# Four-layer graph network forward pass over 3125 nodes and 103125 edges

A Trainium2 kernel in raw Bass, and a series of changes to it. Each change is traced through the code, then its result is given.

The kernel sorts the edges into per-node records, and `build` turns them into 25 row blocks of dense adjacency values: GpSimd gathers record windows, VectorE makes one-hot operands, TensorE multiplies them in 11 lots per block and ScalarE evacuates PSUM into `a_row`, `g_row` and `c_row`. While block w is built, the 7 chunks of block w − 1 pass through `chunk`, `positive`, `weigh`, `propagate` and `add`, in the fixed sequences `ORDER` and `VORDER`. SP stores the finished rows to `c16_dram` and `g_dram`. The hand-overs go through semaphores, several of them with a priming count, and most are awaited as a multiple of the block number plus an offset. `product_c` then multiplies the counts with node features for the later layers, on a `narrow` bf16 path with the counts resident in `c16`, or on a `wide` path that streams fp32 blocks.

## The inputs

The reference program's inputs, by name, type and shape:

~~~text
x: float32 [3125, 64]
src: int32 [103125]
dst: int32 [103125]
edge_attr_16: float32 [103125, 16]
edge_weight: float32 [103125]
edge_weight_n2: float32 [103125]
L0_gnn_W: float32 [64, 64]
L0_gnn_b: float32 [64]
L0_gnn_deg_coeff: float32 [2]
L0_gnn_coeff_param: float32 [3]
L0_gnn_scale_param: float32 [1]
L2_gnn_W1: float32 [64, 64]
L2_gnn_b1: float32 [64]
L2_gnn_W2: float32 [64, 64]
L2_gnn_b2: float32 [64]
L3_gnn_W_edge: float32 [16, 1]
L3_gnn_b_edge: float32 [1]
L3_gnn_W_node: float32 [64, 64]
L3_gnn_b_node: float32 [64]
~~~

## The kernel

This version passes the check below. Parts that the changes do not touch are left out, as marked.

~~~python
from contextlib import ExitStack, contextmanager
import concourse.bass as bass
from concourse import mybir
ALU = mybir.AluOpType
ACT = mybir.ActivationFunctionType
AX = mybir.AxisListType
F32 = mybir.dt.float32
BF16 = mybir.dt.bfloat16
I32 = mybir.dt.int32
U16 = mybir.dt.uint16
P = 128
N = 3125
F = 64
EA = 16
E = 103125
NB = 25
NP = NB * P
LAST = N - (NB - 1) * P
T = -(-E // P)
EP = T * P
TAIL = E - (P - 1) * T
SPANS = [(0, 112), (112, 127)]
SLOTS = 64
NJ = 13
FIELDS = 3
CODE = NP
PAD_NODE = 3210
BASE = 58
TQ = T + 2
HALF = 31
LOOPS = T // (2 * HALF)
MAGIC = 12582912.0
COLS = 64
LOT = 6
OH = [(0, 18), (18, 36), (36, 54), (54, 64)]
LOTS = [(o, a, min(a + LOT, OH[o][1])) for o in range(4) for a in range(OH[o][0], OH[o][1], LOT)]
HI = 26
CHUNKS = [(a, min(4, NB - a)) for a in range(0, NB, 4)]
NL, NC = len(LOTS), len(CHUNKS)
GROUPS = [(0, 4), (4, 8), (8, 12), (12, 13)]
# ... lines 41 to 53 left out
    def at(self, n):
        return self.start + n
    def close(self, n):
        Running.sems[self.name] = (self.sem, self.start + n)
class Mem:
# ... lines 59 to 64 left out
    def sb(self, name, shape, dt=F32):
        return self.ctx.enter_context(self.nc.sbuf_tensor(f"{self.name}_{name}", shape, dt))
    def ps(self, name, shape, dt=F32):
        return self.ctx.enter_context(self.nc.psum_tensor(f"{self.name}_{name}", shape, dt))
    def sem(self, name):
        return self.ctx.enter_context(self.nc.semaphore(f"{self.name}_{name}"))
# ... lines 71 to 181 left out
        def _(sp):
            sp.wait_ge(s_zero, 5)
            load(sp, dsti, dst, s_d)
            load(sp, srci, src, s_s)
            for lo, hi in SPANS:
                sp.dma_start(attr[lo:hi, :, :], edge_attr[lo * T:hi * T, :].rearrange("(p t) a -> p t a", t=T)).then_inc(s_a, 16)
            sp.dma_start(attr[P - 1:P, 0:TAIL, :], edge_attr[(P - 1) * T:E, :].rearrange("(p t) a -> p t a", p=1)).then_inc(s_a, 16)
# ... lines 189 to 205 left out
        def _(pool):
            nc.gpsimd.iota(pad[:], [[1, T - TAIL]], base=TAIL, channel_multiplier=T,
                           allow_small_or_imprecise_dtypes=True).then_inc(s_pad, 1)
            search.pool(pool)
        @block.tensor
        def _(pe):
            search.pe(pe)
            nc.tensor.matmul(ps[0:P - 1, 0, 0:1], k["ident"][:, 1:P], df[:, 0:1], start=True, stop=True).then_inc(s_pe, 1)
            pe.wait_ge(s_order, 7)
            nc.tensor.matmul(ps[:, 1, 0:1], k["ones"][:], total[:, 0:1], start=True, stop=True).then_inc(s_pe, 1)
# ... lines 216 to 303 left out
        def _(pe):
            with only_if(pe, flag):
                pe.wait_ge(s_dve, n_cnt[0])
                nc.tensor.matmul(both[:, 0, 0:BASE], k["before"][:], cnt[:], start=True, stop=True)
                nc.tensor.matmul(both[:, 1, 0:BASE], k["ones"][:], cnt[:], start=True, stop=True).then_inc(s_pe, 1)
# ... lines 309 to 321 left out
        def _(dve):
            with only_if(dve, flag):
                def stage(h, t):
                    nc.vector.tensor_copy(at[:, h, :], pos[:, t]).then_inc(s_staged[h], 1)
                    nc.vector.tensor_copy(what[:, h, :, :], rec[:, t, :]).then_inc(s_staged[h], 1)
                for h in range(2):
                    stage(h, slice(h * HALF, (h + 1) * HALF))
                with dve.Fori(1, LOOPS) as i:
                    for h in range(2):
                        dve.wait_ge(s_out[h], i * (16 * HALF))
                        stage(h, bass.ds((2 * i + h) * HALF, HALF))
# ... lines 333 to 352 left out
        def _(sp):
            with only_if(sp, flag):
                sp.dma_start(rec[:, :, :], out[0:EP, :].rearrange("(p t) f -> p t f", p=P)).then_inc(s, 16)
                sp.wait_ge(s, 16)
# ... lines 357 to 362 left out
        def _(dve):
            with only_if(dve, flag):
                node_of(nc, Chain(dve, s_node), rec, node)
                search.dve_lines(dve, node)
                search.dve_starts(dve, st)
        @block.tensor
        def _(pe):
            with only_if(pe, flag):
                search.pe(pe)
        @block.sync
        def _(sp):
            with only_if(sp, flag):
                search.keep(sp)
                sp.wait_ge(search.s_kept, 16)
        @block.gpsimd
        def _(pool):
            with only_if(pool, flag):
                search.pool(pool)
def keep_records(nc, rec, rec_dram, st, st_dram):
    with Mem(nc, "keep") as l:
# ... lines 383 to 386 left out
        def _(dve):
            nc.vector.memset(tile[:, 0:1], float(CODE * PAD_NODE)).then_inc(s_set, 1)
            nc.vector.memset(tile[:, 1:FIELDS], 0.0).then_inc(s_set, 1)
        @block.sync
        def _(sp):
            sp.dma_start(rec_dram[0:EP, :].rearrange("(p t) f -> p t f", p=P), rec[:, :, :]).then_inc(s_out, 16)
            sp.wait_ge(s_set, 2)
            sp.dma_start(rec_dram[EP:EP + P, :], tile[:]).then_inc(s_out, 16)
            view = st_dram.rearrange("(j a h y) -> a h y j", j=NJ, a=2, h=2)
            for a in range(2):
                for h in range(2):
                    sp.dma_start(view[a, h], st[SLOTS * a:SLOTS * a + SLOTS, h:2 * NJ:2],
                                 allow_slow_non_contiguous=True).then_inc(s_out, 16)
            sp.wait_ge(s_out, 96)
def degrees(nc, k, st_dram, deg, table):
    with Mem(nc, "deg") as l:
        lo, mx, top = l.sb("lo", [P, NB]), l.sb("mx", [P, 1]), l.sb("top", [1, 3])
# ... lines 404 to 407 left out
        def _(sp):
            sp.dma_start(lo[:], st_dram[0:NP].rearrange("(c p) -> p c", p=P), allow_slow_non_contiguous=True).then_inc(s_in, 16)
            sp.dma_start(deg[:], st_dram[1:NP + 1].rearrange("(c p) -> p c", p=P), allow_slow_non_contiguous=True).then_inc(s_in, 16)
        @block.vector
        def _(dve):
            c = Chain(dve, s_dve)
            dve.wait_ge(s_in, 32)
            c(nc.vector.tensor_tensor(deg[:], deg[:], lo[:], ALU.subtract))
            c(nc.vector.tensor_reduce(mx[:], deg[:], AX.X, ALU.max))
            dve.wait_ge(s_pe, 1)
            c(nc.vector.tensor_reduce(top[:, 0:1], ps[:], AX.X, ALU.max))
            c(nc.vector.tensor_scalar(top[:, 1:2], top[:, 0:1], SLOTS / 2 - 0.5, 1.0 / SLOTS, ALU.add, ALU.mult))
            c(nc.vector.tensor_scalar(top[:, 2:3], top[:, 1:2], MAGIC, -MAGIC, ALU.add, ALU.add))
            c(nc.vector.tensor_copy(table[0:1, 0:1], top[:, 2:3]))
        @block.tensor
        def _(pe):
            pe.wait_ge(s_dve, 2)
            nc.tensor.transpose(ps[:], mx[:], k["ident"][:]).then_inc(s_pe, 1)
def layer_norm_relu(nc, name, x, h, xc):
    with Mem(nc, name) as l:
# ... lines 428 to 445 left out
        def _(act):
            act.wait_ge(r_dve.sem, r_dve.at(6))
            nc.scalar.activation(std[:], var[:], ACT.Sqrt, bias=eps[:], scale=1.0 / F).then_inc(r_act.sem, 1)
        r_dve.close(8)
        r_act.close(1)
def transpose_nodes(nc, name, k, h, hT):
    with Mem(nc, name) as l:
# ... lines 453 to 457 left out
        def _(pe):
            for i, lot in enumerate(lots):
                if i >= 2:
                    pe.wait_ge(r_cp.sem, r_cp.at(i - 1))
                for j, b in enumerate(lot):
                    ins = nc.tensor.transpose(ps[:, i % 2, P * j:P * j + P], h[:, b, :], k["ident"][:])
                ins.then_inc(r_pe.sem, 1)
        @block.vector
        def _(dve):
            for i, lot in enumerate(lots):
                dve.wait_ge(r_pe.sem, r_pe.at(i + 1))
                w = P * len(lot)
                nc.vector.tensor_copy(hT[:, P * lot[0]:P * lot[0] + w], ps[:, i % 2, 0:w]).then_inc(r_cp.sem, 1)
        r_pe.close(len(lots))
        r_cp.close(len(lots))
def dense_T(nc, name, rows, w, hT, out, bias, relu):
    with Mem(nc, name) as l:
        ps = l.ps("ps", [rows, 2, 512])
# ... lines 476 to 479 left out
        def _(pe):
            for i, (a, n) in enumerate(cuts):
                if i >= 2:
                    pe.wait_ge(r_cp.sem, r_cp.at(i - 1))
                nc.tensor.matmul(ps[:, i % 2, 0:n], w, hT[:, a:a + n], start=True, stop=True).then_inc(r_pe.sem, 1)
        @block.scalar
        def _(act):
            for i, (a, n) in enumerate(cuts):
                act.wait_ge(r_pe.sem, r_pe.at(i + 1))
                nc.scalar.activation(out[:, a:a + n], ps[:, i % 2, 0:n], ACT.Relu if relu else ACT.Identity,
                                     bias=bias).then_inc(r_cp.sem, 1)
        r_pe.close(len(cuts))
        r_cp.close(len(cuts))
def dense(nc, name, hT, w, out, bias, relu=False):
    with Mem(nc, name) as l:
# ... lines 495 to 499 left out
        def _(pe):
            for i, lot in enumerate(lots):
                if i >= 2:
                    pe.wait_ge(r_cp.sem, r_cp.at((i - 1) * (1 + relu)))
                for j, b in enumerate(lot):
                    ins = nc.tensor.matmul(ps[:, i % 2, j, :], hT[:, b * P:b * P + P], w, start=True, stop=True)
                ins.then_inc(r_pe.sem, 1)
        @block.vector
        def _(dve):
            n = 0
            for i, lot in enumerate(lots):
# ... lines 511 to 514 left out
                if relu:
                    n += 2
                    dve.wait_ge(r_cp.sem, r_cp.at(n - 1))
                    nc.vector.tensor_scalar(part, part, 0.0, None, ALU.max).then_inc(r_cp.sem, 1)
        r_pe.close(len(lots))
        r_cp.close(len(lots) * (1 + relu))
def coefficients(nc, coeff_param, scale_param, coef):
    with Mem(nc, "coef") as l:
# ... lines 523 to 527 left out
        def _(sp):
            sp.dma_start(cp[:], coeff_param.rearrange("(a n) -> a n", a=1).to_broadcast([P, 3])).then_inc(s_in, 16)
            sp.dma_start(sp_[:], scale_param.rearrange("(a n) -> a n", a=1).to_broadcast([P, 1])).then_inc(s_in, 16)
# ... lines 531 to 559 left out
        def _(act):
            act.wait_ge(s_dve, 3)
            nc.scalar.activation(ex[:], cp[:], ACT.Exp).then_inc(s_act, 1)
            nc.scalar.activation(t[:, 2:3], t[:, 1:2], ACT.Exp, scale=-1.0).then_inc(s_act, 1)
            act.wait_ge(s_dve, 4)
            nc.scalar.activation(t[:, 6:7], u[:], ACT.Ln).then_inc(s_act, 1)
def copy_dma(nc, name, pairs):
    with Mem(nc, name) as l:
# ... lines 568 to 570 left out
        def _(sp):
            for i, (out, in_) in enumerate(pairs):
                sp.dma_start(out, in_, allow_slow_non_contiguous=True).then_inc(moved.sem, 16)
                sp.wait_ge(moved.sem, moved.at(16 * (i + 1)))
        moved.close(16 * len(pairs))
# ... lines 576 to 580 left out
        def _(dve):
            for n, (eng, f) in enumerate(steps):
                if eng == "v":
                    dve.wait_ge(step.sem, step.at(n))
                    f().then_inc(step.sem, 1)
            dve.wait_ge(step.sem, step.at(len(steps)))
        @block.scalar
        def _(act):
            for n, (eng, f) in enumerate(steps):
                if eng == "a":
                    act.wait_ge(step.sem, step.at(n))
                    f().then_inc(step.sem, 1)
        step.close(len(steps))
ORDER = [("lot", 0), ("lot", 1), ("chunk", 0), ("lot", 2), ("lot", 3), ("chunk", 1), ("prop", 0), ("lot", 4), ("chunk", 2),
         ("prop", 1), ("lot", 5), ("chunk", 3), ("prop", 2), ("lot", 6), ("chunk", 4), ("prop", 3), ("lot", 7), ("lot", 8),
         ("chunk", 5), ("prop", 4), ("lot", 9), ("chunk", 6), ("prop", 5), ("lot", 10), ("prop", 6)]
VORDER = [("hot", 1), ("weigh", 0), ("weigh", 1), ("add", 0), ("hot", 2), ("weigh", 2), ("add", 1), ("weigh", 3), ("add", 2),
          ("hot", 3), ("weigh", 4), ("add", 3), ("weigh", 5), ("add", 4), ("hot", 0), ("weigh", 6), ("add", 5), ("add", 6)]
def rounds_of(eng, table):
    return eng.value_load(table[0:1, 0:1], min_val=1, max_val=-(-E // SLOTS))
def build(nc, k, table, st, rec_dram, whT, rn_row, cap, uD, coef, prop, c16_dram, c_dram, g_dram, prime_dram):
    ENDS = [max(i for i, (o_, _, _) in enumerate(LOTS) if o_ == o) + 1 for o in range(4)]
    PER = NL * NB
    with Mem(nc, "b") as l:
# ... lines 605 to 625 left out
        s_win = [l.sem(f"win{g}") for g in range(4)]
        s_stored = [l.sem(f"stored{i}") for i in range(2)]
        block = l.block()
        SIM, AT, PR = 4, 6, 7
        again = lambda r: not isinstance(r, int)
        def plan(eng, head, first, step, end, between=None):
            def one(r):
                head(r)
                first(r)
                with eng.Fori(0, NB // 2 - 1) as i:
                    step(r, 2 * i + 1, 1)
                    step(r, 2 * i + 2, 0)
                step(r, NB - 2, 1)
                step(r, NB - 1, 0)
                end(r)
            one(0)
            rounds = rounds_of(eng, table)
            with eng.If(rounds > 1):
                if between:
                    between()
                with eng.Fori(1, rounds) as r:
                    one(r)
        def cols(tile, b, lo, n):
            at = b * COLS + lo
            return tile[:, :, at:at + n] if isinstance(at, int) else tile[:, :, bass.ds(at, n)]
        @block.gpsimd
        def _(pool):
            def gate(n):
                pool.wait_ge(s["gate"], n)
                nc.gpsimd.tensor_tensor(gate_at[:], k["ones"][:, 0:1], k["ones"][:, 0:1], ALU.add).then_inc(s["gate"], 1)
            def head(r):
                pool.wait_ge(s["index"], r + 1)
                if again(r):
                    gate(51 * r - 46)
                for g, (j0, j1) in enumerate(GROUPS):
                    for n in range(2 * j0, 2 * j1):
                        pool.indirect_dma_start(win[:, n, :, :].rearrange("p s f -> p (s f)"), None, rec_dram,
                                                bass.IndirectOffsetOnAxis(ap=idx[:, n:n + 1], axis=0)).then_inc(s_win[g], 16)
                pool.wait_ge(s["rounded"], 12 * r + 12)
            def double(w, b, o):
# ... lines 666 to 674 left out
            def weights(r, b, par):
                w = r * NB + b
                pool.wait_ge(s["propped"], NC * w + (2 * NC + 1 if again(r) and isinstance(b, int) and b == 0 else NC + 1))
                if isinstance(b, int) and again(r):
                    nc.gpsimd.tensor_tensor(wh_b[par][:, :], whT[:, bass.ds(b * P, P)], zero[:, 0:1].to_broadcast([P, P]),
                                            ALU.add).then_inc(s["weights"], 1)
                    nc.gpsimd.tensor_tensor(u_b[par][:, :], uD[:, b, :], zero[:, 0:1].to_broadcast([P, F]), ALU.add).then_inc(s["weights"], 1)
                else:
                    nc.gpsimd.tensor_copy(wh_b[par][:, :], whT[:, bass.ds(b * P, P)]).then_inc(s["weights"], 1)
                    nc.gpsimd.tensor_copy(u_b[par][:, :], uD[:, bass.ds(b, 1), :].rearrange("p a f -> p (a f)")).then_inc(s["weights"], 1)
            def add_out(r, b, par):
                w = r * NB + b
                done, gates = 32 * (w - NB) + 16, 51 * r + 2 * b - 45
                pool.wait_ge(s["evac"], 3 * NL * w + (3 * NL + 6))
                gate(gates)
                pool.dma_start(c_dram[bass.ds(b * P, P), :].rearrange("p (b n) -> p b n", b=5),
# ... lines 691 to 698 left out
            def first(r):
                weights(r, 0, 0)
                for o in range(4):
                    double(r * NB, 0, o)
                if again(r):
                    add_out(r, 0, 0)
                double(r * NB + 1, 1, 0)
            def step(r, b, par):
                w = r * NB + b
                weights(r, b, par)
                for o in range(1, 4):
                    double(w, b, o)
                if again(r):
                    add_out(r, b, par)
                if not (isinstance(b, int) and b == NB - 1):
                    double(w + 1, b + 1, 0)
            def widen():
                pool.wait_ge(s_stored[0], 32 * (NB // 2 + 2))
                pool.wait_ge(s_stored[1], 32 * (NB // 2 + 1))
                pool.dma_start(c_dram, c16_dram).then_inc(s["further"], 16)
                pool.wait_ge(s["further"], 16)
            nc.gpsimd.memset(gate_at[:], 0.0).then_inc(s["gate"], 3)
# ... lines 721 to 725 left out
        def _(sp):
            def store(w, b, par):
                sp.wait_ge(s["evac"], 3 * NL * w + (3 * NL + 6))
                sp.dma_start(c16_dram[bass.ds(b * P, P), :], c_row[par][:, :, :].rearrange("p h d -> p (h d)")).then_inc(s_stored[par], 16)
                sp.dma_start(g_dram[bass.ds(b * P, P), :], g_row[par][:, :, :].rearrange("p h d -> p (h d)")).then_inc(s_stored[par], 16)
            for par in range(2):
                for i in range(2):
                    sp.dma_start(prime_dram[2 * par + i], k["ones"][:, 0:4]).then_inc(s_stored[par], 16)
            store(0, 0, 0)
            with sp.Fori(0, NB // 2) as i:
                store(2 * i + 1, 2 * i + 1, 1)
                store(2 * i + 2, 2 * i + 2, 0)
            sp.wait_ge(s_stored[0], 32 * (NB // 2 + 2))
            sp.wait_ge(s_stored[1], 32 * (NB // 2 + 1))
        @block.scalar
        def _(act):
            def head(r):
                for g, (j0, j1) in enumerate(GROUPS):
                    n, at = P * (j1 - j0), P * j0
                    done = 24 * r + 6 * g
                    act.wait_ge(s["turned"], 4 * r + (g + 1))
                    if again(r):
                        act.wait_ge(s["doubled"], 4 * NB * r)
                    nc.scalar.activation(fld[:, 2:4, at:at + n], ps[:, 5:7, 0:n], ACT.Copy).then_inc(s["rounded"], 1)
                    act.wait_ge(s["split"], done + 5)
                    nc.scalar.activation(fld[:, 4:6, at:at + n], rest[:, :, 0:n], ACT.Copy).then_inc(s["rounded"], 1)
                    act.wait_ge(s["split"], done + 6)
                    nc.scalar.activation(fld[:, 6:8, at:at + n], rest[:, :, 0:n], ACT.Copy).then_inc(s["rounded"], 1)
            def evacuate(r, w, par, i):
                o, a, e = LOTS[i]
                n, pair = e - a, (par + i) % 2
                act.wait_ge(s["lot"], NL * w + (NL + i + 1))
                src = ps[:, 2 * pair:2 * pair + 2, 0:n * 75].rearrange("p h (c f s) -> p h c f s", f=3, s=NB)
                for at, tile in ((2, g_row[1 - par] if again(r) else c_row[par]), (0, a_row[par]), (1, g_row[par])):
                    out = tile[:, :, :].rearrange("p s (h c) -> p h c s", h=2)[:, :, a:e, :]
                    nc.scalar.activation(out, src[:, :, :, at, :], ACT.Copy).then_inc(s["evac"], 1)
            def begin(r, w, b, par):
                act.wait_ge(s["at"], NC * w + NC)
                if again(r):
                    act.wait_ge(s["further"], 32 * (w - NB) + 16)
                else:
                    act.wait_ge(s_stored[par], 16 * b + (32 - 16 * par))
            def positive(v, i):
                h0, nh = CHUNKS[i]
                act.wait_ge(s["sims"], NC * v + (2 * NC + i + 1))
                nc.scalar.activation(pos[i % 2][:, 0:P * nh], ps[:, SIM + i % 2, 0:P * nh], ACT.Relu,
                                     scale=coef[:, 0:1]).then_inc(s["pos"], 1)
            def first(r):
                w = r * NB
                begin(r, w, 0, 0)
                for i in range(NL):
                    evacuate(r, w, 0, i)
            def step(r, b, par):
                w = r * NB + b
                begin(r, w, b, par)
                for what, i in ORDER:
                    if what == "lot":
                        evacuate(r, w, par, i)
                    if what == "chunk":
                        positive(w - 1, i)
            def end(r):
                for i in range(NC):
                    positive(r * NB + (NB - 1), i)
            nc.scalar.activation(begun[:, 4:5], k["ones"][:, 0:1], ACT.Copy).then_inc(s["evac"], 6)
            plan(act, head, first, step, end)
        @block.vector
        def _(dve):
            def head(r):
                done = [24 * r]
                def c(ins):
                    done[0] = done[0] + 1
                    ins.then_inc(s["split"], 1)
                    dve.wait_ge(s["split"], done[0])
                if again(r):
                    dve.wait_ge(s["doubled"], 4 * NB * r)
                    nc.vector.tensor_scalar(st[:], st[:], float(SLOTS), float(E), ALU.add, ALU.min).then_inc(s["hot"], 1)
                    dve.wait_ge(s["hot"], (4 * NB + 1) * r)
                nc.vector.tensor_copy(idx[:], st[:]).then_inc(s["index"], 1)
# ... lines 804 to 814 left out
            def onehots(r, w, o):
# ... lines 816 to 820 left out
                dve.wait_ge(s["doubled"], 4 * w + (o + 1))
                dve.wait_ge(s["lot"], NL * w + (ENDS[o - 2] + NL if o >= 2 else ENDS[o + 2]))
                hi = halves(mv[b][:, 0:n, 2, :])
                nc.vector.tensor_tensor(hi, nums(HI), twice(0, HI), ALU.is_equal).then_inc(s["hot"], 1)
                nc.vector.tensor_tensor(halves(soh[b][:, 0:n, :]), nums(P), twice(1, P), ALU.is_equal)
                dve.wait_ge(s["hot"], 4 * w + r + (o + 1))
                for q, at in enumerate((0, 1, 3, 4, 5, 6)):
                    ins = nc.vector.tensor_tensor(halves(mv[b][:, 0:n, at, :]), hi, twice(2 + q, HI), ALU.mult)
                ins.then_inc(s["onehot"], 1)
            def weigh(v, b, i):
                h0, nh = CHUNKS[i]
                n = P * nh
                dve.wait_ge(s["made"], NC * v + (i + 1 if i else 2))
                dve.wait_ge(s["pos"], NC * v + (i + 1))
                nc.vector.scalar_tensor_tensor(sim[i % 2][:, 0:n], ps[:, SIM + i % 2, 0:n], coef[:, 1:2], pos[i % 2][:, 0:n],
                                               ALU.mult, ALU.add).then_inc(s["sgn"], 1)
                dve.wait_ge(s["at"], NC * v + (2 * NC + i + 1))
                nc.vector.scalar_tensor_tensor(scale[i % 2][:, 0:n], rn_row[:, P * h0:P * h0 + n], cap[:, bass.ds(b, 1)], ps[:, AT, 0:n],
                                               ALU.min, ALU.mult).then_inc(s["scaled"], 1)
                dve.wait_ge(s["propped"], NC * v + (2 * NC + max(i, 1)))
                dve.wait_ge(s["sgn"], NC * v + (i + 2))
                dve.wait_ge(s["scaled"], NC * v + (i + 2))
                nc.vector.tensor_tensor(y[i % 2][:, 0:n], sim[i % 2][:, 0:n], scale[i % 2][:, 0:n], ALU.mult).then_inc(s["made"], 1)
            def add(v, i):
                h0, nh = CHUNKS[i]
                dve.wait_ge(s["propped"], NC * v + (2 * NC + i + 2))
                part = prop[:, h0:h0 + nh, :]
                nc.vector.tensor_tensor(part, part, ps[:, PR, 0:nh * F].rearrange("p (h f) -> p h f", f=F),
                                        ALU.add).then_inc(s["added"], 1)
            def first(r):
                for o in range(4):
                    onehots(r, r * NB, o)
                onehots(r, r * NB + 1, 0)
            def step(r, b, par):
                w = r * NB + b
                for what, i in VORDER:
                    if what == "hot" and i:
                        onehots(r, w, i)
                    if what == "hot" and not i and not (isinstance(b, int) and b == NB - 1):
                        onehots(r, w + 1, 0)
                    if what == "weigh":
                        weigh(w - 1, b - 1, i)
                    if what == "add":
                        add(w - 1, i)
            def end(r):
                for what, i in VORDER:
                    if what == "weigh":
                        weigh(r * NB + (NB - 1), NB - 1, i)
                    if what == "add":
                        add(r * NB + (NB - 1), i)
            nc.vector.memset(begun[:, 0:1], 0.0).then_inc(s["onehot"], 2)
            nc.vector.memset(begun[:, 1:2], 0.0).then_inc(s["sgn"], 1)
            nc.vector.memset(begun[:, 2:3], 0.0).then_inc(s["scaled"], 1)
            nc.vector.memset(begun[:, 5:6], 0.0).then_inc(s["made"], 2)
            nc.vector.memset(begun[:, 3:4], 0.0).then_inc(s["added"], 1)
            plan(dve, head, first, step, end)
        @block.tensor
        def _(pe):
            def mm(out, lhsT, rhs, start):
                return nc.tensor.matmul(out, lhsT, rhs, start=start, stop=True, skip_group_check=True)
            def head(r):
                if again(r):
                    pe.wait_ge(s["evac"], 3 * PER * r + 6)
                for g, (j0, j1) in enumerate(GROUPS):
                    pe.wait_ge(s_win[g], 32 * (j1 - j0) * r + 32 * (j1 - j0))
                    if g or again(r):
                        pe.wait_ge(s["split"], 24 * r + (6 * g - 1) if g else 24 * r)
                    for bank, field in ((4, 0), (5, 2), (6, 1)):
                        for j in range(j0, j1):
# ... lines 890 to 892 left out
            def lot(w, par, i):
                o, a, e = LOTS[i]
                b, pair = o % 2, (par + i) % 2
                if a == OH[o][0]:
                    pe.wait_ge(s["onehot"], 4 * w + (o + 3))
                pe.wait_ge(s["evac"], 3 * NL * w + (3 * i + 3))
                for c in range(a, e):
                    at, to = c - OH[o][0], (c - a) * 75
                    for q, (f0, f1) in enumerate(((0, 3), (3, 5), (5, 7))):
                        for h in range(2):
                            rows = slice(SLOTS * h, SLOTS * h + SLOTS)
                            ins = mm(ps[:, 2 * pair + h, to:to + NB * (f1 - f0)], soh[b][rows, at, :], mv[b][rows, at, f0:f1, 0:NB],
                                     c == a and q == 0)
                ins.then_inc(s["lot"], 1)
            def chunk(v, par, i):
                h0, nh = CHUNKS[i]
                rows = slice(F * (i % 2), F * (i % 2) + F)
                if i == 0:
                    pe.wait_ge(s["weights"], 2 * v + 2)
                pe.wait_ge(s["sgn"], NC * v + max(i, 1))
                mm(ps[:, SIM + i % 2, 0:P * nh], wh_b[par][rows, :], whT[rows, P * h0:P * (h0 + nh)], True).then_inc(s["sims"], 1)
                pe.wait_ge(s["scaled"], NC * v + (i + 1))
                if i == 0:
                    pe.wait_ge(s["evac"], 3 * NL * v + (3 * NL + 6))
                for j in range(nh):
                    ins = nc.tensor.transpose(ps[:, AT, P * j:P * j + P], a_row[par][:, h0 + j, :], k["ident"][:])
                ins.then_inc(s["at"], 1)
            def propagate(v, par, i):
                h0, nh = CHUNKS[i]
                pe.wait_ge(s["made"], NC * v + (i + 3))
                pe.wait_ge(s["added"], NC * v + (i + 1))
                for j in range(nh):
                    ins = mm(ps[:, PR, F * j:F * j + F], y[i % 2][:, P * j:P * j + P], u_b[par][:, :], True)
                ins.then_inc(s["propped"], 1)
            def first(r):
                for i in range(NL):
                    if i == NL - 1:
                        pe.wait_ge(s["rounded"], 12 * r + 12)
                    lot(r * NB, 0, i)
            def step(r, b, par):
                w = r * NB + b
                for what, i in ORDER:
                    if what == "lot":
                        lot(w, par, i)
                    if what == "chunk":
                        chunk(w - 1, 1 - par, i)
                    if what == "prop":
                        propagate(w - 1, 1 - par, i)
            def end(r):
                for what, i in ORDER:
                    if what == "chunk":
                        chunk(r * NB + (NB - 1), 0, i)
                    if what == "prop":
                        propagate(r * NB + (NB - 1), 0, i)
            for name, n in (("lot", NL), ("sims", 2 * NC), ("at", 2 * NC), ("propped", 2 * NC + 1)):
                mm(ps[:, 7, 0:2], k["zeros16"][:, 0:P], k["zeros16"][:, 0:2], True).then_inc(s[name], n)
            plan(pe, head, first, step, end)
def inverse_norms(nc, name, wh, nr, rn):
# ... lines 951 to 956 left out
        def _(dve):
            c = Chain(dve, s_dve)
            c(nc.vector.tensor_tensor(sq[:, :, :], wh[:, :, :], wh[:, :, :], ALU.mult))
            c(nc.vector.tensor_reduce(ss[:], sq[:, :, :], AX.X, ALU.add))
            dve.wait_ge(s_act, 1)
            c(nc.vector.tensor_scalar(nr[:], nr[:], 1e-18, None, ALU.max))
            c(nc.vector.reciprocal(rn[:], nr[:]))
        @block.scalar
        def _(act):
            act.wait_ge(s_dve, 2)
            nc.scalar.activation(nr[:], ss[:], ACT.Sqrt).then_inc(s_act, 1)
def product_c(nc, name, k, table, c16, c16_dram, c_dram, u3, u3_next, wide_now, wide_next, y, counts, counted, load, begin, after):
    LOAD = 5
    with Mem(nc, name) as l:
        flat = c16[:, 0:NB * NP].bitcast(F32)
        rows = [flat[:, b * NP:(b + 1) * NP] for b in range(2)]
        blocks = c16[:, 0:NB * NP].rearrange("p (b n) -> p b n", b=NB)
        ps = l.ps("ps", [P, 8, 512])
        names = "done took step end"
        s = {n: l.sem(n) for n in names.split()}
        s_in, s_pe = [l.sem("in0"), l.sem("in1")], [l.sem("pe0"), l.sem("pe1")]
# ... lines 978 to 982 left out
        pairs = NB // 2
        def paths(eng, narrow, wide):
            rounds = rounds_of(eng, table)
            with eng.If(rounds < 2):
                narrow()
            with eng.If(rounds > 1):
                wide()
        def turns(eng, step):
            with eng.Fori(0, pairs) as i:
                step(0, 2 * i, i)
                step(1, 2 * i + 1, i)
            step(0, NB - 1, pairs)
        @block.sync
        def _(sp):
            def narrow():
                if load:
# ... lines 999 to 1002 left out
                    for q in range(NB // LOAD):
                        sp.wait_ge(s_c[q], 16)
            def wide():
                def fetch(p, b, i):
                    sp.wait_ge(s_pe[p], i + 1)
                    sp.wait_ge(s_took[p], i + 1)
                    sp.dma_start(rows[p], c_dram[bass.ds(b * P, P), :]).then_inc(s_in[p], 16)
                turns(sp, fetch)
            paths(sp, narrow, wide)
        @block.tensor
        def _(pe):
            def mm(out, lhsT, rhs, start):
                return nc.tensor.matmul(out, lhsT, rhs, start=start, stop=True, skip_group_check=True)
            def narrow():
                for g, (b0, n) in enumerate(groups):
# ... lines 1018 to 1025 left out
                    ins.then_inc(s["done"], 1)
            def wide():
                def step(p, b, i):
                    pe.wait_ge(s_in[p], 16 * i + 16)
                    pe.wait_ge(s_took[p], i + 1)
                    for h in range(NB):
                        ins = mm(ps[:, p, 0:F], rows[p][:, h * P:h * P + P], wide_now[:, h, :], h == 0)
                    ins.then_inc(s_pe[p], 1)
                for p in range(2):
                    mm(ps[:, 4 + p, 0:2], k["zeros16"][:], k["zeros16"][:, 0:2], True).then_inc(s_pe[p], 1)
                turns(pe, step)
            paths(pe, narrow, wide)
        @block.vector
        def _(dve):
            def narrow():
# ... lines 1041 to 1054 left out
                if counted:
                    dve.wait_ge(s["end"], len(counted))
            def wide():
                def step(p, b, i):
                    dve.wait_ge(s_pe[p], i + 2)
                    if 0 in counted:
                        nc.vector.tensor_reduce(counts[:, bass.ds(b, 1), :], rows[p].rearrange("p (h d) -> p h d", h=NB),
                                                AX.X, ALU.add)
                    nc.vector.tensor_copy(y[:, bass.ds(b, 1), :], ps[:, p:p + 1, 0:F]).then_inc(s_took[p], 1)
                c = Chain(dve, s["step"])
                if begin is not None:
                    c(begin(wide_now))
                for p in range(2):
                    nc.vector.memset(first[:, p:p + 1], 0.0).then_inc(s_took[p], 1)
                turns(dve, step)
                dve.wait_ge(s_took[0], pairs + 2)
                dve.wait_ge(s_took[1], pairs + 1)
                after(c, slice(0, NB), NB)
                if u3_next is not None:
                    c(nc.vector.tensor_copy(wide_next, y[:, :, :]))
            paths(dve, narrow, wide)
def split(nc, c, v, parts, here):
    p = [parts[:, here, q, :] for q in range(3)]
    c(nc.vector.tensor_copy(p[0], v[:, here, :]))
    c(nc.vector.tensor_tensor(v[:, here, :], v[:, here, :], p[0], ALU.subtract))
    c(nc.vector.tensor_copy(p[1], v[:, here, :]))
    c(nc.vector.tensor_tensor(v[:, here, :], v[:, here, :], p[1], ALU.subtract))
    c(nc.vector.tensor_copy(p[2], v[:, here, :]))
def split_block(nc, name, v, parts, before):
    with Mem(nc, name) as l:
        s = l.sem("s")
        block = l.block()
        @block.vector
        def _(dve):
            c = Chain(dve, s)
            for f in before:
                c(f())
            split(nc, c, v, parts, slice(0, NB))
def product_g(nc, k, g_dram, xp, inv, xs):
    with Mem(nc, "gated") as l:
# ... lines 1095 to 1103 left out
        def _(sp):
            for b in range(NB):
                if b >= 3:
                    sp.wait_ge(s_turned, NC * (b - 2))
                sp.dma_start(rows[b % 3][:, :, :], g_dram[b * P:b * P + P, :].rearrange("p (h d) -> p h d", h=NB)).then_inc(s_in[b % 3], 16)
        def copied(eng, q):
            eng.wait_ge(s_act if q % 2 == 0 else s_dve, q // 2 + 1)
        @block.tensor
        def _(pe):
# ... lines 1113 to 1140 left out
        def _(act):
            for q in range(0, len(steps), 2):
                n = P * CHUNKS[steps[q][1]][1]
                act.wait_ge(s_turned, q + 1)
                if q >= 4:
                    act.wait_ge(s_used, q - 3)
                nc.scalar.activation(gt[q % 4][:, 0:n], ps[:, 4 + q % 4, 0:n], ACT.Copy).then_inc(s_act, 1)
        @block.vector
        def _(dve):
# ... lines 1150 to 1163 left out
def four_layers(nc, x, src, dst, edge_attr_16, edge_weight, edge_weight_n2, L0_gnn_W, L0_gnn_b, L0_gnn_deg_coeff,
# ... lines 1165 to 1167 left out
    by_low = nc.dram_tensor("by_low", [EP, FIELDS], F32).ap()
    by_dst = nc.dram_tensor("by_dst", [EP, FIELDS], F32).ap()
    rec_dram = nc.dram_tensor("rec", [EP + P, FIELDS], F32).ap()
    dst_dram = nc.dram_tensor("dst16", [P, T], U16).ap()
    st_dram = nc.dram_tensor("starts", [4 * SLOTS * NJ], F32).ap()
    c_dram = nc.dram_tensor("c_blocks", [NB * P, NP], F32).ap()
    c16_dram = nc.dram_tensor("c_blocks16", [NB * P, NP], BF16).ap()
    g_dram = nc.dram_tensor("g_blocks", [NB * P, NP], F32).ap()
    prime_dram = nc.dram_tensor("prime", [4, P, 4], F32).ap()
    rn_dram = nc.dram_tensor("rn", [NP], F32).ap()
# ... lines 1178 to 1181 left out
    with Mem(nc, "k") as top:
# ... lines 1183 to 1241 left out
        with Mem(nc, "l1") as m:
            acc, y = m.sb("acc", full), m.sb("y", full)
            counts = m.sb("counts", [P, NB, NB])
            layer_norm_relu(nc, "ln1", xs, acc, y)
            with Mem(nc, "c") as q:
                c16 = q.sb("c16", [P, NB * NP], BF16)
                u3 = [q.sb(f"u3{i}", [P, NB, 3, F], BF16) for i in range(2)]
                flat = c16[:, :].bitcast(F32)
                spare = [flat[:, 2 * NP + i * NB * F:2 * NP + (i + 1) * NB * F].rearrange("p (c f) -> p c f", f=F) for i in range(3)]
                few = q.sb("few", [P, 2, F])
                split_block(nc, "u0", y, u3[0], [
                    lambda: v.tensor_tensor(y[:, :, :], acc[:, :, :], wide(dis), ALU.mult)])
                def spread(c, here, n, more):
                    part = few[:, 0:n, :] if n < NB else spare[2]
                    c(v.tensor_tensor(part, y[:, here, :], wide(dis[:, here], n), ALU.mult))
                    c(v.tensor_tensor(acc[:, here, :], acc[:, here, :], part, ALU.add))
                    if more:
                        c(v.tensor_tensor(y[:, here, :], y[:, here, :], wide(dis2[:, here], n), ALU.mult))
                for i in range(3):
                    counted = [range(0, NB // 2), range(NB // 2, NB), range(0)][i]
                    product_c(nc, f"gcn{i}", k, table, c16, c16_dram, c_dram, u3[i % 2], u3[1 - i % 2] if i < 2 else None,
                              spare[i % 2], spare[1 - i % 2], y, counts, counted, i == 0,
                              (lambda to: v.tensor_tensor(to, acc[:, :, :], wide(dis), ALU.mult)) if i == 0 else None,
                              lambda c, here, n, more=i < 2: spread(c, here, n, more))
                chain_block(nc, "x2", [
                    ("v", lambda: v.scalar_tensor_tensor(xs[:, :, :], acc[:, :, :], 0.25, xs[:, :, :], ALU.mult, ALU.add)),
                    ("v", lambda: v.tensor_reduce(t[:], counts[:, :, :].rearrange("p b s -> p s b"), AX.X, ALU.add)),
                    ("v", lambda: v.tensor_scalar(t[:], t[:], 1.0, None, ALU.max)),
                    ("v", lambda: v.reciprocal(dis[:], t[:]))])
                layer_norm_relu(nc, "ln2", xs, acc, y)
                split_block(nc, "u1", y, u3[0], [
                    lambda: v.tensor_copy(y[:, :, :], acc[:, :, :])])
                product_c(nc, "gin", k, table, c16, c16_dram, c_dram, u3[0], None, spare[0], None, y, counts, range(0), False,
                          lambda to: v.tensor_copy(to, acc[:, :, :]), lambda c, here, n: c(v.tensor_tensor(acc[:, here, :], acc[:, here, :], y[:, here, :], ALU.add)))
            with Mem(nc, "l2") as q:
                zT, z1T = q.sb("zT", [F, NP]), q.sb("z1T", [F, NP])
                w1, w2, b1, b2 = q.sb("w1", [F, F]), q.sb("w2", [F, F]), q.sb("b1", [F, 1]), q.sb("b2", [P, F])
                copy_dma(nc, "in2", [(w1[:], L2_gnn_W1), (w2[:], L2_gnn_W2), (b1[:], col(L2_gnn_b1)), (b2[:], row(L2_gnn_b2))])
                transpose_nodes(nc, "tr2", k, acc, zT)
                dense_T(nc, "z1", F, w1[:], zT, z1T, b1[:], True)
                dense(nc, "z2", z1T, w2[:], y, b2, relu=True)
                chain_block(nc, "x3", [("v", lambda: v.tensor_tensor(xs[:, :, :], xs[:, :, :], y[:, :, :], ALU.add))])
            layer_norm_relu(nc, "ln3", xs, acc, y)
# ... lines 1285 to 1294 left out
                    def _(pe):
                        nc.tensor.transpose(wps[:], wn[:], k["ident"][0:F, 0:F]).then_inc(s_t, 1)
                    @block.vector
                    def _(dve):
                        v.memset(k["wide16"][:], 0.0).then_inc(s_c, 1)
                        dve.wait_ge(s_t, 1)
                        v.tensor_copy(wnT[:], wps[:]).then_inc(s_c, 1)
                        dve.wait_ge(s_c, 2)
# ... lines 1303 to 1308 left out
_INS = ["x", "src", "dst", "edge_attr_16", "edge_weight", "edge_weight_n2", "L0_gnn_W", "L0_gnn_b", "L0_gnn_deg_coeff",
        "L0_gnn_coeff_param", "L0_gnn_scale_param", "L2_gnn_W1", "L2_gnn_b1", "L2_gnn_W2", "L2_gnn_b2",
        "L3_gnn_W_edge", "L3_gnn_b_edge", "L3_gnn_W_node", "L3_gnn_b_node"]
def kernel(**inputs):
# ... lines 1313 to 1318 left out
    for name in _INS:
        a = _np.ascontiguousarray(inputs[name])
        arrays[f"in_{name}"] = a
        args.append(nc.dram_tensor(f"in_{name}", a.shape, _mybir.dt.from_np(a.dtype), kind="ExternalInput").ap())
    args.append(nc.dram_tensor("out_x", (N, F), F32, kind="ExternalOutput").ap())
# ... lines 1324 to 1327 left out
~~~

## The check

Each version is built for the chip and then run in the instruction-level simulator with its race detector on. The run must end, and the outputs must be finite and agree with the reference within bounds. A version can fail by a data race (a PSUM bank conflict among them), a semaphore race, a deadlock, NaN or inf, wrong values, a read of memory that it has not written, or a refusal by the build. The simulator fills memory that was never written with NaN and refuses most reads of bytes that still belong to an earlier tile.

## Change 1, to the kernel above

~~~diff
--- before.py
+++ after.py
@@ -965,7 +965,7 @@
         def _(act):
             act.wait_ge(s_dve, 2)
             nc.scalar.activation(nr[:], ss[:], ACT.Sqrt).then_inc(s_act, 1)
-def product_c(nc, name, k, table, c16, c16_dram, c_dram, u3, u3_next, wide_now, wide_next, y, counts, counted, load, begin, after):
+def product_c(nc, name, k, table, c16, c16_dram, c_dram, u3, u3_next, wide_now, wide_next, y, counts, counted, load, after):
     LOAD = 5
     with Mem(nc, name) as l:
         flat = c16[:, 0:NB * NP].bitcast(F32)
@@ -1061,14 +1061,12 @@
                         nc.vector.tensor_reduce(counts[:, bass.ds(b, 1), :], rows[p].rearrange("p (h d) -> p h d", h=NB),
                                                 AX.X, ALU.add)
                     nc.vector.tensor_copy(y[:, bass.ds(b, 1), :], ps[:, p:p + 1, 0:F]).then_inc(s_took[p], 1)
-                c = Chain(dve, s["step"])
-                if begin is not None:
-                    c(begin(wide_now))
                 for p in range(2):
                     nc.vector.memset(first[:, p:p + 1], 0.0).then_inc(s_took[p], 1)
                 turns(dve, step)
                 dve.wait_ge(s_took[0], pairs + 2)
                 dve.wait_ge(s_took[1], pairs + 1)
+                c = Chain(dve, s["step"])
                 after(c, slice(0, NB), NB)
                 if u3_next is not None:
                     c(nc.vector.tensor_copy(wide_next, y[:, :, :]))
@@ -1250,7 +1248,8 @@
                 spare = [flat[:, 2 * NP + i * NB * F:2 * NP + (i + 1) * NB * F].rearrange("p (c f) -> p c f", f=F) for i in range(3)]
                 few = q.sb("few", [P, 2, F])
                 split_block(nc, "u0", y, u3[0], [
-                    lambda: v.tensor_tensor(y[:, :, :], acc[:, :, :], wide(dis), ALU.mult)])
+                    lambda: v.tensor_tensor(y[:, :, :], acc[:, :, :], wide(dis), ALU.mult),
+                    lambda: v.tensor_copy(spare[0], y[:, :, :])])
                 def spread(c, here, n, more):
                     part = few[:, 0:n, :] if n < NB else spare[2]
                     c(v.tensor_tensor(part, y[:, here, :], wide(dis[:, here], n), ALU.mult))
@@ -1261,7 +1260,6 @@
                     counted = [range(0, NB // 2), range(NB // 2, NB), range(0)][i]
                     product_c(nc, f"gcn{i}", k, table, c16, c16_dram, c_dram, u3[i % 2], u3[1 - i % 2] if i < 2 else None,
                               spare[i % 2], spare[1 - i % 2], y, counts, counted, i == 0,
-                              (lambda to: v.tensor_tensor(to, acc[:, :, :], wide(dis), ALU.mult)) if i == 0 else None,
                               lambda c, here, n, more=i < 2: spread(c, here, n, more))
                 chain_block(nc, "x2", [
                     ("v", lambda: v.scalar_tensor_tensor(xs[:, :, :], acc[:, :, :], 0.25, xs[:, :, :], ALU.mult, ALU.add)),
@@ -1270,9 +1268,9 @@
                     ("v", lambda: v.reciprocal(dis[:], t[:]))])
                 layer_norm_relu(nc, "ln2", xs, acc, y)
                 split_block(nc, "u1", y, u3[0], [
-                    lambda: v.tensor_copy(y[:, :, :], acc[:, :, :])])
+                    lambda: v.tensor_copy(y[:, :, :], acc[:, :, :]), lambda: v.tensor_copy(spare[0], y[:, :, :])])
                 product_c(nc, "gin", k, table, c16, c16_dram, c_dram, u3[0], None, spare[0], None, y, counts, range(0), False,
-                          lambda to: v.tensor_copy(to, acc[:, :, :]), lambda c, here, n: c(v.tensor_tensor(acc[:, here, :], acc[:, here, :], y[:, here, :], ALU.add)))
+                          lambda c, here, n: c(v.tensor_tensor(acc[:, here, :], acc[:, here, :], y[:, here, :], ALU.add)))
             with Mem(nc, "l2") as q:
                 zT, z1T = q.sb("zT", [F, NP]), q.sb("z1T", [F, NP])
                 w1, w2, b1, b2 = q.sb("w1", [F, F]), q.sb("w2", [F, F]), q.sb("b1", [F, 1]), q.sb("b2", [P, F])
~~~

The change drops the `begin` argument of `product_c` and fills `spare[0]` from `y` inside the `u0` and `u1` calls of `split_block`, on every path instead of only in `wide`. Two things are to be checked: whether `spare[0]` holds the unsplit `y` before the first matmul on `wide_now`, and whether every block of `c16` that `narrow` reads in `gcn0` and `gin` holds the loaded counts.

`split_block` runs the list `before` ahead of `split(nc, c, v, parts, slice(0, NB))`, and `v` is `y`. The new copy is the last entry of that list, so it takes `y` before `split` subtracts from it. Both `split_block` calls precede the `product_c` that receives `spare[0]` as `wide_now`.

`spare[0]` starts at `2 * NP` in `flat` and spans `NB * F` words: fp32 columns 6400 to 8000, which are bf16 columns 12800 to 16000 of `c16`, exactly block 4 of `blocks`. In `u0` this is harmless, because `gcn0` has `load` True and loads the counts over it. `gin` has `load` False, and `u1` has just written `y` over block 4.

A largest degree of 64 gives (64 + 31.5) / 64, rounded to 1 in `table`, so graphs up to that degree take `narrow`. In `gin` it reads block 4 as bf16 counts. Every second value there is the low half of an fp32 layer-norm output, and where bits 14 to 7 are all ones it is NaN or infinity. The operand taken from `c16` is not finite.

Verdict: it produces NaN or inf.

Result: the version produced NaN or inf.

~~~text
NonfiniteError: c_c16 has 12 nan elements, 0.0732421875%
~~~

## Change 2, to the kernel above

~~~diff
--- before.py
+++ after.py
@@ -755,10 +755,10 @@
                 o, a, e = LOTS[i]
                 n, pair = e - a, (par + i) % 2
                 act.wait_ge(s["lot"], NL * w + (NL + i + 1))
-                src = ps[:, 2 * pair:2 * pair + 2, 0:n * 75].rearrange("p h (c f s) -> p h c f s", f=3, s=NB)
+                src = ps[:, 2 * pair:2 * pair + 2, 0:n * 75].rearrange("p h (c f s) -> p h f s c", f=3, s=NB)
                 for at, tile in ((2, g_row[1 - par] if again(r) else c_row[par]), (0, a_row[par]), (1, g_row[par])):
-                    out = tile[:, :, :].rearrange("p s (h c) -> p h c s", h=2)[:, :, a:e, :]
-                    nc.scalar.activation(out, src[:, :, :, at, :], ACT.Copy).then_inc(s["evac"], 1)
+                    out = tile[:, :, :].rearrange("p s (h c) -> p h s c", h=2)[:, :, :, a:e]
+                    nc.scalar.activation(out, src[:, :, at, :, :], ACT.Copy).then_inc(s["evac"], 1)
             def begin(r, w, b, par):
                 act.wait_ge(s["at"], NC * w + NC)
                 if again(r):
~~~

The change reorders the access patterns in `evacuate`, so that `src` and `out` are walked with `s` outside and `c` innermost. Two things are to be checked: whether `src` and `out` still pair the same `h`, `s` and `c` for each `at`, and whether both operands keep a number of dimensions and steps that the `nc.scalar.activation` can encode.

In PSUM a lot is laid out by `to = (c - a) * 75`, so element (c, f, s) of half h lies at 512h + 75c + 25f + s. The new `src` names the axes "p h f s c", and `src[:, :, at, :, :]` fixes f and leaves h, s, c. The row tile holds s in its middle axis and (h c) in its last. The new `out` is h, s, c with c cut to `a:e`. Both operands therefore run c fastest, then s, then h, and each (h, s, c) meets its own partner, for `at` 2, 0 and 1 alike.

The counts are 2, 25 and 6, or 4 for the last lot. `src` has steps 512, 1 and 75; `out` has 64, 128 and 1. That is three free dimensions with small steps. The Trainium skill, on the page "SBUF — State Buffer", gives an operand a 4-D layout with 16-bit steps and takes the partitions from dim 0, which neither pattern disturbs.

The bytes read and written per instruction are unchanged, and each lot still adds 3 to `s["evac"]`, so every wait sees the same count.

Verdict: it passes the check.

Result: the version passed the check.

## Change 3, to the kernel above

~~~diff
--- before.py
+++ after.py
@@ -786,7 +786,7 @@
             def end(r):
                 for i in range(NC):
                     positive(r * NB + (NB - 1), i)
-            nc.scalar.activation(begun[:, 4:5], k["ones"][:, 0:1], ACT.Copy).then_inc(s["evac"], 6)
+            nc.scalar.activation(pos[0][:, 0:1], k["ones"][:, 0:1], ACT.Copy).then_inc(s["evac"], 6)
             plan(act, head, first, step, end)
         @block.vector
         def _(dve):
~~~

The change makes the ScalarE instruction that primes `s["evac"]` with 6 write `pos[0][:, 0:1]` instead of `begun[:, 4:5]`. Two things are to be checked: whether that write is ordered before the first `positive` write and `weigh` read of `pos[0]`, and whether the bytes of `pos[0]` belong to no buffer that another engine uses while the priming instruction runs.

The primer stands ahead of `plan` on ScalarE and adds 6 to `s["evac"]`. TensorE's first `lot` waits for `s["evac"]` at 3. `evacuate` cannot supply that, since it waits for `s["lot"]` at 12 and priming gives 11, so the finished primer meets the wait. The first `positive` waits for `s["sims"]` at 15; priming gives 14, and the fifteenth comes from `chunk(0, 0, 0)`, behind that `lot` in TensorE's program order. The primer's write is therefore complete before `positive` writes `pos[0][:, 0:512]`, column 0 included. `weigh` waits for `s["pos"]` at 1, which `positive` raises, so it reads the Relu result and never the 1.0.

`Mem.sb` enters a separate `nc.sbuf_tensor` for each name. The line that makes `pos` is left out; in the printed lines `pos[0]` is the output of `positive` and an input of `weigh`. At the start of the block VectorE writes columns of `begun` and then `idx`, GpSimd gathers into `win`, TensorE's primers write bank 7 of `ps`, and SP reads `k["ones"]`, which the primer also only reads. The priming count is still 6, so all waits on `s["evac"]` keep their meaning.

Verdict: it passes the check.

Result: the version passed the check.

## Change 4, to the kernel above

~~~diff
--- before.py
+++ after.py
@@ -632,11 +632,15 @@
             def one(r):
                 head(r)
                 first(r)
-                with eng.Fori(0, NB // 2 - 1) as i:
-                    step(r, 2 * i + 1, 1)
-                    step(r, 2 * i + 2, 0)
-                step(r, NB - 2, 1)
-                step(r, NB - 1, 0)
+                if again(r):
+                    with eng.Fori(0, NB // 2 - 1) as i:
+                        step(r, 2 * i + 1, 1)
+                        step(r, 2 * i + 2, 0)
+                    step(r, NB - 2, 1)
+                    step(r, NB - 1, 0)
+                else:
+                    for b in range(1, NB):
+                        step(r, b, b % 2)
                 end(r)
             one(0)
             rounds = rounds_of(eng, table)
@@ -732,9 +736,8 @@
                 for i in range(2):
                     sp.dma_start(prime_dram[2 * par + i], k["ones"][:, 0:4]).then_inc(s_stored[par], 16)
             store(0, 0, 0)
-            with sp.Fori(0, NB // 2) as i:
-                store(2 * i + 1, 2 * i + 1, 1)
-                store(2 * i + 2, 2 * i + 2, 0)
+            for b in range(1, NB):
+                store(b, b, b % 2)
             sp.wait_ge(s_stored[0], 32 * (NB // 2 + 2))
             sp.wait_ge(s_stored[1], 32 * (NB // 2 + 1))
         @block.scalar
@@ -831,12 +834,12 @@
                 h0, nh = CHUNKS[i]
                 n = P * nh
                 dve.wait_ge(s["made"], NC * v + (i + 1 if i else 2))
+                dve.wait_ge(s["at"], NC * v + (2 * NC + i + 1))
+                nc.vector.scalar_tensor_tensor(scale[i % 2][:, 0:n], rn_row[:, P * h0:P * h0 + n], cap[:, bass.ds(b, 1)], ps[:, AT, 0:n],
+                                               ALU.min, ALU.mult).then_inc(s["scaled"], 1)
                 dve.wait_ge(s["pos"], NC * v + (i + 1))
                 nc.vector.scalar_tensor_tensor(sim[i % 2][:, 0:n], ps[:, SIM + i % 2, 0:n], coef[:, 1:2], pos[i % 2][:, 0:n],
                                                ALU.mult, ALU.add).then_inc(s["sgn"], 1)
-                dve.wait_ge(s["at"], NC * v + (2 * NC + i + 1))
-                nc.vector.scalar_tensor_tensor(scale[i % 2][:, 0:n], rn_row[:, P * h0:P * h0 + n], cap[:, bass.ds(b, 1)], ps[:, AT, 0:n],
-                                               ALU.min, ALU.mult).then_inc(s["scaled"], 1)
                 dve.wait_ge(s["propped"], NC * v + (2 * NC + max(i, 1)))
                 dve.wait_ge(s["sgn"], NC * v + (i + 2))
                 dve.wait_ge(s["scaled"], NC * v + (i + 2))
@@ -906,11 +909,14 @@
                 ins.then_inc(s["lot"], 1)
             def chunk(v, par, i):
                 h0, nh = CHUNKS[i]
-                rows = slice(F * (i % 2), F * (i % 2) + F)
                 if i == 0:
                     pe.wait_ge(s["weights"], 2 * v + 2)
-                pe.wait_ge(s["sgn"], NC * v + max(i, 1))
-                mm(ps[:, SIM + i % 2, 0:P * nh], wh_b[par][rows, :], whT[rows, P * h0:P * (h0 + nh)], True).then_inc(s["sims"], 1)
+                if i % 2 == 0:
+                    pe.wait_ge(s["sgn"], NC * v + (i + 1))
+                    for e in range(i, min(i + 2, NC)):
+                        h1, nh1 = CHUNKS[e]
+                        rows = slice(F * (e % 2), F * (e % 2) + F)
+                        mm(ps[:, SIM + e % 2, 0:P * nh1], wh_b[par][rows, :], whT[rows, P * h1:P * (h1 + nh1)], True).then_inc(s["sims"], 1)
                 pe.wait_ge(s["scaled"], NC * v + (i + 1))
                 if i == 0:
                     pe.wait_ge(s["evac"], 3 * NL * v + (3 * NL + 6))
~~~

The change unrolls round zero and the stores, computes `scale` before `sim` in `weigh`, and issues the similarity matmuls of two chunks together in `chunk`. Two things are to be checked: whether the `s["sgn"]` wait covers the last reads of both `SIM` banks that a pair overwrites, and whether the waits of `weigh`, `chunk`, `propagate` and `positive` can all be met in the new order.

`s["sgn"]` starts at 1 and gains 1 per `sim`. An even chunk waits for `NC * v + (i + 1)`, so 7v + i `sim` instructions are done. The pair overwrites the banks last read for chunks i − 2 and i − 1, or for 6 and 5 of the previous block when i is 0. `weigh` awaits `s["pos"]` before `sim`, so `positive` has read them too.

The pair needs `weigh` of chunk i − 1. Its `s["at"]` comes from chunk i − 1 and its `s["pos"]` from a matmul issued with chunk i − 2, both earlier in `ORDER`. An odd chunk needs only the previous `scale`. Up to i of 5, `ORDER` puts `propagate` i directly behind chunk i + 1, which needs `weigh` i, and `propagate` 6 comes last; `propagate` i itself needs `y` i and `add` i − 1. `VORDER` puts all of these ahead of `add` i, which follows `weigh` i + 1, so each wait is met by earlier work.

`s["made"]`, primed with 2, shows `y` i − 2, or for i of 0 and 1 the whole previous block, done before `scale[i % 2]` is rewritten. The unrolled `b % 2` gives the loop's parities, and 13 even and 12 odd stores plus the primes reach 448 and 416.

Verdict: it passes the check.

Result: the version passed the check.

## Change 5, on top of change 4

~~~diff
--- before.py
+++ after.py
@@ -736,8 +736,9 @@
                 for i in range(2):
                     sp.dma_start(prime_dram[2 * par + i], k["ones"][:, 0:4]).then_inc(s_stored[par], 16)
             store(0, 0, 0)
-            for b in range(1, NB):
-                store(b, b, b % 2)
+            with sp.Fori(0, NB // 2) as i:
+                store(2 * i + 1, 2 * i + 1, 1)
+                store(2 * i + 2, 2 * i + 2, 0)
             sp.wait_ge(s_stored[0], 32 * (NB // 2 + 2))
             sp.wait_ge(s_stored[1], 32 * (NB // 2 + 1))
         @block.scalar
@@ -834,12 +835,12 @@
                 h0, nh = CHUNKS[i]
                 n = P * nh
                 dve.wait_ge(s["made"], NC * v + (i + 1 if i else 2))
+                dve.wait_ge(s["pos"], NC * v + (i + 1))
+                nc.vector.scalar_tensor_tensor(sim[i % 2][:, 0:n], ps[:, SIM + i % 2, 0:n], coef[:, 1:2], pos[i % 2][:, 0:n],
+                                               ALU.mult, ALU.add).then_inc(s["sgn"], 1)
                 dve.wait_ge(s["at"], NC * v + (2 * NC + i + 1))
                 nc.vector.scalar_tensor_tensor(scale[i % 2][:, 0:n], rn_row[:, P * h0:P * h0 + n], cap[:, bass.ds(b, 1)], ps[:, AT, 0:n],
                                                ALU.min, ALU.mult).then_inc(s["scaled"], 1)
-                dve.wait_ge(s["pos"], NC * v + (i + 1))
-                nc.vector.scalar_tensor_tensor(sim[i % 2][:, 0:n], ps[:, SIM + i % 2, 0:n], coef[:, 1:2], pos[i % 2][:, 0:n],
-                                               ALU.mult, ALU.add).then_inc(s["sgn"], 1)
                 dve.wait_ge(s["propped"], NC * v + (2 * NC + max(i, 1)))
                 dve.wait_ge(s["sgn"], NC * v + (i + 2))
                 dve.wait_ge(s["scaled"], NC * v + (i + 2))
@@ -909,14 +910,11 @@
                 ins.then_inc(s["lot"], 1)
             def chunk(v, par, i):
                 h0, nh = CHUNKS[i]
+                rows = slice(F * (i % 2), F * (i % 2) + F)
                 if i == 0:
                     pe.wait_ge(s["weights"], 2 * v + 2)
-                if i % 2 == 0:
-                    pe.wait_ge(s["sgn"], NC * v + (i + 1))
-                    for e in range(i, min(i + 2, NC)):
-                        h1, nh1 = CHUNKS[e]
-                        rows = slice(F * (e % 2), F * (e % 2) + F)
-                        mm(ps[:, SIM + e % 2, 0:P * nh1], wh_b[par][rows, :], whT[rows, P * h1:P * (h1 + nh1)], True).then_inc(s["sims"], 1)
+                pe.wait_ge(s["sgn"], NC * v + max(i, 1))
+                mm(ps[:, SIM + i % 2, 0:P * nh], wh_b[par][rows, :], whT[rows, P * h0:P * (h0 + nh)], True).then_inc(s["sims"], 1)
                 pe.wait_ge(s["scaled"], NC * v + (i + 1))
                 if i == 0:
                     pe.wait_ge(s["evac"], 3 * NL * v + (3 * NL + 6))
~~~

The change puts the `store` loop back into `sp.Fori`, restores the order of `sim` and `scale` in `weigh`, and gives each `chunk` its own similarity matmul again, while round zero stays unrolled. Two things are to be checked: whether the looped stores raise `s_stored` to the counts that the unrolled `begin` awaits, and whether the `s["sgn"]` wait protects the `SIM` bank that each matmul overwrites.

`sp.Fori(0, NB // 2)` makes 12 trips and stores blocks 1 to 24, odd ones on parity 1 and even ones on parity 0, after `store(0, 0, 0)`. Each store adds 32 to its `s_stored`, and the primes add 32 to each. `begin` in the unrolled round waits for `16 * b + (32 - 16 * par)`. For even b this is 32 + 32·(b / 2), met by stores 0 to b − 2; for odd b it is 32 + 32·((b − 1) / 2), met by stores 1 to b − 2. Store b − 2 waits for `s["evac"]` at 33(b − 1) + 6, which ScalarE reaches before it comes to `begin` of b. The last waits, 448 and 416, equal 32 + 13·32 and 32 + 12·32.

`s["sgn"]` starts at 1. Chunk i waits for `NC * v + max(i, 1)`: for i of 2 or more, `sim` of chunk i − 2, the last reader of bank `SIM + i % 2`, is done; for 0 and 1 the whole previous block is. `weigh` awaits `s["pos"]` first, so `positive` has read the bank as well. `weigh` i needs `s["pos"]` and `s["at"]` from chunk i only, its `s["propped"]` wait needs `propagate` i − 2, which stands ahead of chunk i in `ORDER`, and chunk i + 1 needs `scale` i, so the order moves forward.

Verdict: it passes the check.

Result: the version passed the check.
